# Moving one tile's row gather in eight of the groups from the Pool queue to row-by-row loads issued by the Sync engine

A Trainium2 kernel in raw Bass, reviewed for correctness before it was run.

## The reference

~~~python
import numpy as np
import jax
import jax.numpy as jnp
def _softmax(x, axis=-1):
    return jax.nn.softmax(x, axis=axis)
def _gelu(x):
    return jax.nn.gelu(x, approximate=True)
def _silu(x):
    return jax.nn.silu(x)
def _sigmoid(x):
    return jax.nn.sigmoid(x)
def _layernorm(x, axis=-1, eps=1e-05):
    m = jnp.mean(x, axis=axis, keepdims=True)
    v = jnp.var(x, axis=axis, keepdims=True)
    return (x - m) / jnp.sqrt(v + eps)
def _scatter_add(tgt, idx, src, axis=0):
    return tgt.at[idx].add(src)
def _segment_sum(src, seg, n):
    return jax.ops.segment_sum(src, seg, n)
kernel_name = 'mk_gnn_resnorm_d1_gnn_r32_e8a216'
def setup_inputs(seed: int=0):
    np.random.seed(seed)
    _w = jnp.asarray
    def _rec_inputs():
        import jax
        import jax.numpy as jnp
        _gk = jax.random.key(seed)
        x = -0.0005121 + 1.001 * jax.random.normal(jax.random.fold_in(_gk, 1), (3125, 64), jnp.float32)
        _s = jax.random.randint(jax.random.fold_in(_gk, 2), (25000,), 0, 3125, jnp.int32)
        _d = jax.random.randint(jax.random.fold_in(_gk, 3), (25000,), 0, 3125, jnp.int32)
        _loop = jnp.arange(3125, dtype=jnp.int32)
        src = jnp.concatenate([_s, _d, _loop])
        dst = jnp.concatenate([_d, _s, _loop])
        _o = jnp.argsort(dst, stable=True)
        src = src[_o]
        dst = dst[_o]
        edge_weight1 = jax.random.uniform(jax.random.fold_in(_gk, 12), (53125, 1), jnp.float32, 0.0, 0.999999)
        return (x, src, dst, edge_weight1)
    x, src, dst, edge_weight1 = _rec_inputs()
    def _L0_gnn_setup():
        import jax, jax.numpy as jnp
        import numpy as np
        N_NODES = 50000
        N_EDGES = 25000
        NODE_NF = 64
        HIDDEN_NF = 128
        def _linear_params(key, fan_in, fan_out):
            kw, kb = jax.random.split(key)
            bound = 1.0 / np.sqrt(fan_in)
            W = jax.random.uniform(kw, (fan_in, fan_out), minval=-bound, maxval=bound, dtype=jnp.float32)
            b = jax.random.uniform(kb, (fan_out,), minval=-bound, maxval=bound, dtype=jnp.float32)
            return (W, b)
        key = jax.random.key(seed)
        ks = jax.random.split(key, 8)
        h = jax.random.normal(ks[0], (N_NODES, NODE_NF), dtype=jnp.float32)
        row = jax.random.randint(ks[1], (N_EDGES,), 0, N_NODES)
        col = jax.random.randint(ks[2], (N_EDGES,), 0, N_NODES)
        dist = jax.random.uniform(ks[3], (N_EDGES, 1), dtype=jnp.float32)
        eW1, eb1 = _linear_params(ks[4], 2 * NODE_NF + 1, HIDDEN_NF)
        eW2, eb2 = _linear_params(ks[5], HIDDEN_NF, HIDDEN_NF)
        nW1, nb1 = _linear_params(ks[6], HIDDEN_NF + NODE_NF, HIDDEN_NF)
        nW2, nb2 = _linear_params(ks[7], HIDDEN_NF, NODE_NF)
        return {'h': h, 'row': row, 'col': col, 'dist': dist, 'eW1': eW1, 'eb1': eb1, 'eW2': eW2, 'eb2': eb2, 'nW1': nW1, 'nb1': nb1, 'nW2': nW2, 'nb2': nb2}
    _L0_gnn_all = _L0_gnn_setup()
    _L0_gnn_in = {k: v for k, v in _L0_gnn_all.items() if k in ('eW1', 'eb1', 'eW2', 'eb2', 'nW1', 'nb1', 'nW2', 'nb2')}
    del _L0_gnn_all
    return {'x': x, 'src': src, 'dst': dst, 'edge_weight1': edge_weight1, 'L0_gnn_eW1': _L0_gnn_in['eW1'], 'L0_gnn_eb1': _L0_gnn_in['eb1'], 'L0_gnn_eW2': _L0_gnn_in['eW2'], 'L0_gnn_eb2': _L0_gnn_in['eb2'], 'L0_gnn_nW1': _L0_gnn_in['nW1'], 'L0_gnn_nb1': _L0_gnn_in['nb1'], 'L0_gnn_nW2': _L0_gnn_in['nW2'], 'L0_gnn_nb2': _L0_gnn_in['nb2']}
def reference(x, src, dst, edge_weight1, L0_gnn_eW1, L0_gnn_eb1, L0_gnn_eW2, L0_gnn_eb2, L0_gnn_nW1, L0_gnn_nb1, L0_gnn_nW2, L0_gnn_nb2):
    import jax
    import jax.numpy as jnp
    def _L0_gnn_ref(h, row, col, dist, eW1, eb1, eW2, eb2, nW1, nb1, nW2, nb2):
        import jax, jax.numpy as jnp
        import numpy as np
        N_NODES = 50000
        N_EDGES = 25000
        NODE_NF = 64
        HIDDEN_NF = 128
        def _linear_params(key, fan_in, fan_out):
            kw, kb = jax.random.split(key)
            bound = 1.0 / np.sqrt(fan_in)
            W = jax.random.uniform(kw, (fan_in, fan_out), minval=-bound, maxval=bound, dtype=jnp.float32)
            b = jax.random.uniform(kb, (fan_out,), minval=-bound, maxval=bound, dtype=jnp.float32)
            return (W, b)
        edge_in = jnp.concatenate([h[row], h[col], dist], axis=1)
        e = jax.nn.silu(edge_in @ eW1 + eb1)
        e = jax.nn.silu(e @ eW2 + eb2)
        agg = jax.ops.segment_sum(e, row, num_segments=h.shape[0])
        node_in = jnp.concatenate([h, agg], axis=1)
        out = jax.nn.silu(node_in @ nW1 + nb1) @ nW2 + nb2
        return out
    x = _layernorm(x + _L0_gnn_ref(x, src, dst, edge_weight1, L0_gnn_eW1, L0_gnn_eb1, L0_gnn_eW2, L0_gnn_eb2, L0_gnn_nW1, L0_gnn_nb1, L0_gnn_nW2, L0_gnn_nb2), axis=-1)
    return x
_drawn_inputs = setup_inputs
def setup_inputs(seed=0):
    import zlib
    import numpy as np
    out = dict(_drawn_inputs(seed))
    spreads = {}
    factors = {'edge_weight1': 39.441, 'L0_gnn_nb1': 4.257}
    for name, (base, spread) in spreads.items():
        noise = np.random.default_rng([zlib.crc32(name.encode()), seed]).standard_normal(out[name].shape)
        drawn = base * np.exp(spread * noise) if base else spread * noise
        out[name] = jnp.asarray(drawn.astype(out[name].dtype))
    for name, factor in factors.items():
        out[name] = (out[name] * factor).astype(out[name].dtype)
    return out
~~~

## The kernel before

This version passed the check below.

Parts that the change does not touch are left out, as marked.

~~~python
from contextlib import ExitStack
import concourse.bass as bass
from concourse import mybir
F32 = mybir.dt.float32
BF16 = mybir.dt.bfloat16
I32 = mybir.dt.int32
ALU = mybir.AluOpType
ACT = mybir.ActivationFunctionType
AX = mybir.AxisListType
ENG = mybir.EngineType
NODES, NF, HID = 3125, 64, 128
EDGES = 53125
LO = 125
WIN = NODES // LO
EP = 125
ECOL = EDGES // EP
SLOT = 128
GT = 4
SPLITS = 3
EPS = 1e-5
ROUND = 1.5 * 2.0 ** 23
LOAD = [50, 30, 40, 46, 52, 52, 52, 52, 51]
CHUNKS = len(LOAD)
COL0 = [sum(LOAD[:k]) for k in range(CHUNKS)]
EVEN = [n + n % 2 for n in LOAD]
LEFT = WIN * (SLOT - 1)
# ... lines 27 to 29 left out
FULL = [full_tiles(k) for k in range(CHUNKS)]
COLS = [n + WIN for n in FULL]
SURE = [-(-(EP * sum(LOAD[:k + 1]) - LEFT) // SLOT) for k in range(CHUNKS)]
FLUSH = EDGES // SLOT
TILES = FLUSH + WIN
GROUPS = TILES // GT
TABLE = 512
CMAX, NMAX, BATCH = max(COLS), max(EVEN), 6
V = 4
HALF = WIN // 2 + 1
WSPLIT = [(0, HALF), (HALF, WIN)]
RING = 6
ENC = 8192
TAG = 1 << 29
assert sum(LOAD) == ECOL and TILES % GT == 0 and all(n % 2 == 0 for n in LOAD[:-1]) and V * CMAX <= 512
assert all(EP * COL0[k] // SLOT + FULL[k] <= TABLE for k in range(CHUNKS)) and EP * max(LOAD) + SLOT <= 8000
def chunk_of(g):
    for k in range(CHUNKS):
        if GT * (g + 1) <= SURE[k]:
# ... lines 49 to 52 left out
MATCH, SCAN, TOTAL, OFFSET, SUM, SLOTS, DEST, WINDOW, SORT, READ, CARRY, CLOSE, ENCODE, NODE_X, RESIDUAL = (
    "match", "scan", "total", "offset", "sum", "slots", "dest", "window", "sort", "read", "carry", "close", "encode",
    "node_x", "residual")
VECTOR, TENSOR = {}, {}
# ... lines 57 to 63 left out
def plan():
# ... lines 65 to 88 left out
    for k in range(4, CHUNKS):
# ... lines 90 to 99 left out
        at(VECTOR, a + 5, (SUM, k, 1))
        at(TENSOR, a + 6, (CARRY, k, 0))
        at(VECTOR, a + 6, (WINDOW, k, 0), (SLOTS, k, 0))
        steps = [21, 21, 22, 23, 23, 24, 25, 25, 26] if k == 4 else list(range(a + 6, a + 6 + len(batches(k))))
        sorts(k, *steps)
        last = steps[-1]
        at(TENSOR, last, (CLOSE, k, 0))
        at(VECTOR, last + 2, (READ, k, 0))
    for n in range(6):
        at(TENSOR, 84 + 2 * n, (NODE_X, n, 0))
    for i in range(4):
        at(VECTOR, 85 + 2 * i, (RESIDUAL, 0, i))
plan()
assert all((READ, k, 0) in sum((VECTOR.get(s, []) for s in range(SURE[k - 1] // GT - 1)), []) for k in range(1, CHUNKS))
CODED = {0: (0, COL0[1]), 1: (COL0[1], COL0[2]), 2: (COL0[2], COL0[3]), 3: (COL0[3], COL0[4]), 4: (COL0[4], ECOL)}
CODED_STEP = {3: 2, 8: 3, 10: 4}
CARRY_AT = {s: k for s, parts in TENSOR.items() for name, k, i in parts if name == CARRY}
BAT0 = [sum(len(batches(j)) for j in range(k)) for k in range(CHUNKS)]
FLUSH_GROUP = FLUSH // GT
SPANS = [(max(0, GT * n - FLUSH % GT), GT * n + GT - FLUSH % GT) for n in range(TILES // GT - FLUSH_GROUP)]
assert SPANS[-1][1] == WIN
PAIRS = [(b, min(b + 2, WIN)) for b in range(0, WIN, 2)]
PAIR_SPANS = [(a, min(a + 4, len(PAIRS))) for a in range(0, len(PAIRS), 4)]
PARTS = [(s, b, min(b + 4, WIN)) for s in range(1, SPLITS) for b in range(0, WIN, 4)]
USE_PQ = len(PAIR_SPANS)
USE_PARTS = USE_PQ + len(PAIRS)
USES = USE_PARTS + len(PARTS)
def part_use(s, b1):
    if s == 0:
        return USE_PQ + (b1 + 1) // 2 - 1
    return USE_PARTS + PARTS.index((s, (b1 - 1) // 4 * 4, b1))
OUT_SPANS = [(0, SPANS[1][1])] + SPANS[2:]
OUTS = len(OUT_SPANS)
LAST_SPLIT = [(0, 13), (13, 21), (21, WIN)]
ACT_SQUARES = (0, 1, 3)
ROWS = [(0, 112), (112, LO)]
def build(nc, x, src, dst, edge_weight, eW1, eb1, eW2, eb2, nW1, nb1, nW2, nb2, out):
    with ExitStack() as ctx:
        def sb(name, shape, dt=F32):
            return ctx.enter_context(nc.sbuf_tensor(name, shape, dt))
        def ps(name, shape, dt=F32):
            return ctx.enter_context(nc.psum_tensor(name, shape, dt))
        def sem(name):
            return ctx.enter_context(nc.semaphore(name))
        q_table = nc.dram_tensor("q_table", [NODES, HID], F32).ap()
        iota_i = sb("iota_i", [128, 512], I32)
        part_i = sb("part_i", [128, 1], I32)
        dest_i = sb("dest_i", [1, V, WIN], I32)
        iota_f = sb("iota_f", [128, 512])
        iota0_b = sb("iota0_b", [128, 128], BF16)
        iota1_b = sb("iota1_b", [128, 128], BF16)
        iota_w = sb("iota_w", [EP, WIN, 2], BF16)
        dest_c = sb("dest_c", [1, V, WIN])
        part_f = sb("part_f", [128, 1])
        four_p = sb("four_p", [128, 1])
        ident_f = sb("ident_f", [128, 128])
        ident_b = sb("ident_b", [128, 128], BF16)
        minus_b = sb("minus_b", [128, 128], BF16)
        pick_b = sb("pick_b", [SPLITS, SPLITS * SPLITS], BF16)
        before = sb("before", [128, 128])
        ones = sb("ones", [128, 128])
        ones3 = sb("ones3", [SPLITS, 128], BF16)
        w1_sb = sb("w1_sb", [2 * NF, 2, 2, HID])
# ... lines 163 to 172 left out
        x_sb = sb("x_sb", [LO, WIN * NF])
        xT = sb("xT", [2 * NF, len(PAIRS), LO])
        q_in_sb = sb("q_in_sb", [128, WIN * HID])
        q_sb = q_in_sb[0:LO, :].rearrange("p (b f) -> p b f", b=WIN)
# ... lines 177 to 186 left out
        enc_i = sb("enc_i", [EP, V - 1, ECOL], I32)
        enc_t = sb("enc_t", [EP, 2, ECOL], I32)
        load = sb("load", [EP, ECOL, V, 2], BF16)
        in_win = sb("in_win", [EP, WIN * NMAX], BF16)
        count = sb("count", [EP, WIN * NMAX], BF16)
        place = [sb(f"place{i}", [EP, WIN * (NMAX // 2)]) for i in range(2)]
        slot, tile, up, whole, delta = (sb(n, [EP, NMAX]) for n in ("slot", "tile", "up", "whole", "delta"))
        col2 = sb("col2", [EP, NMAX, 2], BF16)
        row2 = sb("row2", [EP, NMAX, 2], BF16)
# ... lines 196 to 201 left out
        upto_col = sb("upto_col", [WIN, 1])
        ge = sb("ge", [WIN, CMAX])
        queue_f = sb("queue_f", [1, CHUNKS + 1])
        queue_i = sb("queue_i", [1, CHUNKS + 1], I32)
        dest_hot = sb("dest_hot", [V * WIN, V, CMAX], BF16)
        rest = sb("rest", [128, V, WIN], BF16)
        restT = sb("restT", [V * WIN, 128], BF16)
        row_hot = sb("row_hot", [EP, 2, BATCH, SLOT], BF16)
        col_hot = sb("col_hot", [EP, 2, BATCH, CMAX], BF16)
        load_hot = sb("load_hot", [EP, 2, BATCH, V, CMAX], BF16)
        lo_i, low_i, w_i = (sb(n, [128, CMAX], I32) for n in ("lo_i", "low_i", "w_i"))
        w_rest = sb("w_rest", [128, 3, CMAX])
        lo2 = sb("lo2", [128, TABLE, 2], BF16)
        w_parts = sb("w_parts", [128, TABLE, SPLITS], BF16)
        q_index = sb("q_index", [128, TABLE], I32)
        p_at = sb("p_at", [1, TABLE], I32)
        agg_at = sb("agg_at", [1, TABLE], I32)
        q_rows = sb("q_rows", [128, RING, GT, HID])
        hot = sb("hot", [128, 3, GT, 128], BF16)
        hot32 = sb("hot32", [128, 4, GT, LO])
        hotT = sb("hotT", [128, 2, GT * 128], BF16)
        h1 = sb("h1", [128, 2, GT * 128])
        e2 = sb("e2", [128, 2, GT * 128])
        hT = sb("hT", [HID, 4, GT * LO])
        hT_first = sb("hT_first", [HID, LO])
        hid_sb = sb("hid_sb", [HID, 2, GT * LO])
        n2_sum = sb("n2_sum", [HID, 1])
        yc = x_sb[:].rearrange("p (b f) -> p b f", b=WIN)
        square = sb("square", [LO, NF])
        squared = sb("squared", [LO, GT, NF])
        stat = sb("stat", [LO, 4, WIN])
        eps_sb = sb("eps_sb", [LO, 1])
        sort_ps = [ps(f"sort_ps{i}", [128, V, 128]) for i in range(2)]
        turn_ps = ps("turn_ps", [128, 512])
        hotT_ps = turn_ps[:, 0:256].bitcast(BF16)
        restT_ps = turn_ps[0:V * WIN, 256:320].bitcast(BF16)
        flat_ps = [t[:].rearrange("p v c -> p (v c)") for t in sort_ps]
        earlier_ps = [t[0:EP, 0:WIN] for t in flat_ps]
        all_ps = [t[0:EP, 32:32 + WIN] for t in flat_ps]
        dest_ps = [t[0:V * WIN, 64:65] for t in flat_ps]
        upto_ps = [t[0:WIN, 66:67] for t in flat_ps]
        window_ps = [t[0:1, 128:256] for t in flat_ps]
        pre_ps = [ps(f"pre_ps{i}", [128, 512]) for i in range(2)]
        e_ps = [ps(f"e_ps{i}", [128, 512]) for i in range(2)]
        seg_ps = ps("seg_ps", [128, 512])
        y_banks = [e_ps[1], turn_ps, pre_ps[0], e_ps[0], turn_ps, pre_ps[0]]
        hid_banks = [flat_ps[0], flat_ps[1]] * 3 + [pre_ps[1]]
        work_ps = [pre_ps[0], pre_ps[1], e_ps[0], e_ps[1]]
        names = ("src_in src_rest_in dst_in w_landed x_in w1_in b2_in_sem w2_in nodes_in iotas_ready fills_ready zeros_ready "
                 "v_done ident_ready consts_ready agg_clear work_ready work_read wc_in "
                 "b2_ps_ready b2_copied q_stored enc_ready load_ready "
                 "totals_ready offsets_ready dest_ready dests_ready upto_ready window_ready window_read rest_ready restT_ready "
                 "to_ready hots_ready sort_mm sorted_ready index_ready sort_read w_split w_full w_parted "
                 "hot_ready w_placed hotT_ps_ready hotT_ready hot32_ready pre_ready h1_ready e_ready e2_ready seg_ready "
                 "agg_added agg_whole hx_ps_ready hx_ready x_centred hid_ps_ready hid_summed hid_ready y_ready y_read ln_var ln_squares ln_sd ln_done out_stored").split()
        (src_in, src_rest_in, dst_in, w_landed, x_in, w1_in, b2_in_sem, w2_in, nodes_in, iotas_ready, fills_ready, zeros_ready,
         v_done, ident_ready, consts_ready, agg_clear, work_ready, work_read, wc_in,
         b2_ps_ready, b2_copied, q_stored, enc_ready, load_ready,
         totals_ready, offsets_ready, dest_ready, dests_ready, upto_ready, window_ready, window_read, rest_ready, restT_ready,
         to_ready, hots_ready, sort_mm, sorted_ready, index_ready, sort_read, w_split, w_full, w_parted,
         hot_ready, w_placed, hotT_ps_ready, hotT_ready, hot32_ready, pre_ready, h1_ready, e_ready, e2_ready, seg_ready,
         agg_added, agg_whole, hx_ps_ready, hx_ready, x_centred, hid_ps_ready, hid_summed, hid_ready, y_ready, y_read, ln_var, ln_squares, ln_sd, ln_done, out_stored) = (
            sem(n) for n in names)
        rows_in = [sem(f"rows_in{i}") for i in range(RING)]
        HOTS = 1 + V
        FILLS = 7
        def table(t, t0, n, width):
            flat = t[:].rearrange("p t e -> p (t e)")
            at = slice(t0 * width, (t0 + n) * width) if isinstance(t0, int) else bass.ds(t0 * width, n * width)
            return flat[:, at].rearrange("p (t e) -> p t e", e=width)
        def windows_of(t, n):
            b0, b1 = SPANS[n]
            return t[:, 0:(b1 - b0) * LO].rearrange("p (b l) -> p b l", b=b1 - b0)
        block = ctx.enter_context(nc.Block())
        @block.sync
        def _(sp):
            def load_nodes(c0, c1, landed):
                for a, b in ROWS:
                    sp.dma_start(src_i[a:b, c0:c1], src.rearrange("(p t) -> p t", p=EP)[a:b, c0:c1]).then_inc(landed, 16)
            load_nodes(*CODED[0], src_in)
            for a, b in ROWS:
                sp.dma_start(w_in[a:b, :], edge_weight.rearrange("(p t) o -> p (t o)", p=EP)[a:b, :]).then_inc(w_landed, 16)
            for a, b in ROWS:
                sp.dma_start(dst_i[a:b, :], dst.rearrange("(p t) -> p t", p=EP)[a:b, :]).then_inc(dst_in, 16)
            load_nodes(COL0[1], ECOL, src_rest_in)
            sp.dma_start(eb1_sb[:], eb1.rearrange("(f a) -> f a", a=1)).then_inc(w2_in, 16)
            sp.dma_start(bw_in[:, 0, :], eb2.rearrange("(a f) -> a f", a=1)).then_inc(b2_in_sem, 16)
            sp.dma_start(bw_in[:, 1, :], eW1[2 * NF:2 * NF + 1, :]).then_inc(b2_in_sem, 16)
            sp.dma_start(w2_sb[:], eW2).then_inc(w2_in, 16)
            for e in range(2):
                sp.dma_start(n1x_sb[NF * e:NF * e + NF, e, :], nW1[0:NF, :]).then_inc(nodes_in, 16)
            sp.dma_start(n1a_sb[:], nW1[NF:NF + HID, :]).then_inc(nodes_in, 16)
            sp.dma_start(nb1_sb[:], nb1.rearrange("(f a) -> f a", a=1)).then_inc(nodes_in, 16)
            sp.dma_start(n2_sb[:], nW2).then_inc(nodes_in, 16)
            sp.dma_start(nb2_sb[:], nb2.rearrange("(a f) -> a f", a=1).to_broadcast([LO, NF])).then_inc(nodes_in, 16)
            q_rows_out = q_table.rearrange("(p b) f -> p b f", b=WIN)
            for n0, n1 in ((0, 7), (7, len(PAIRS))):
                sp.wait_ge(work_read, USE_PQ + n1)
                b0, b1 = PAIRS[n0][0], PAIRS[n1 - 1][1]
                for a, b in ROWS:
                    sp.dma_start(q_rows_out[a:b, b0:b1, :], q_sb[a:b, b0:b1, :]).then_inc(q_stored, 16)
            sp.wait_ge(b2_copied, SPLITS)
            sp.dma_start(p_table[LO:128].rearrange("p b s f -> p b (s f)"),
                         bw_part[:, 1].rearrange("p s f -> p (s f)").unsqueeze(1).to_broadcast([SPLITS, WIN, SPLITS * HID])) \
                .then_inc(wc_in, 16)
            for i, (b0, b1) in enumerate(LAST_SPLIT):
                sp.wait_ge(ln_done, i + 1)
                for a, b in ROWS:
                    sp.dma_start(out.rearrange("(p b) f -> p b f", b=WIN)[a:b, b0:b1, :],
                                 yc[a:b, b0:b1, :]).then_inc(out_stored, 16)
            sp.wait_ge(out_stored, 32 * len(LAST_SPLIT))
        @block.scalar
        def _(act):
            A = nc.scalar
            for a, b in ROWS:
                act.dma_start(x_sb[a:b, :], x.rearrange("(p b) f -> p (b f)", b=WIN)[a:b, :]).then_inc(x_in, 16)
            for e in range(2):
                act.dma_start(w1_sb[NF * e:NF * e + NF, :, e, :],
                              eW1[0:2 * NF, :].rearrange("(q p) f -> p q f", q=2)).then_inc(w1_in, 16)
            def clear(t):
                A.activation(t[:], ones[:, 0:1].to_broadcast([HID, NODES]), ACT.Copy, scale=0.0).then_inc(agg_clear, 1)
            act.wait_ge(fills_ready, 1)
            clear(agg[0])
            def twice(values):
                return values.unsqueeze(2).to_broadcast([EP, values.shape[1], 2])
            def high(t, a, b):
                return t[:, a:b].bitcast(BF16).rearrange("p (c e) -> p c e", e=2)[:, :, 1]
            def load_twice(v, a, b):
                t = w_in if v == 0 else enc_i[:, v - 1, :]
                A.activation(load[:, a:b, v, :], twice(high(t, a, b)), ACT.Copy).then_inc(load_ready, 1)
            def load_coded(k):
# ... lines 333 to 398 left out
            def place_weights(g):
                act.wait_ge(hot_ready, g + 1)
                if g == 0 or chunk_of(g) != chunk_of(g - 1):
                    act.wait_ge(w_parted, chunk_of(g) + 1)
                A.activation(hot[:, g % 3, :, LO:128], w_parts[:, GT * g:GT * g + GT, :], ACT.Copy).then_inc(w_placed, 1)
            def convert(g):
# ... lines 405 to 407 left out
            def turned(g):
                act.wait_ge(hotT_ps_ready, g + 1)
                if g >= 2:
                    act.wait_ge(pre_ready, g - 1)
                if g in CARRY_AT:
                    A.activation(restT[:], restT_ps, ACT.Copy).then_inc(restT_ready, 1)
                A.activation(hotT[:, g % 2, :], hotT_ps, ACT.Copy).then_inc(hotT_ready, 1)
            def silu1(m):
                act.wait_ge(pre_ready, m + 1)
                if m >= 2:
                    act.wait_ge(e_ready, m - 1)
# ... lines 419 to 424 left out
            def node_x(n):
                b0, b1 = SPANS[n]
                act.wait_ge(hx_ps_ready, n + 1)
                act.wait_ge(q_stored, 64)
                A.activation(hx[:, b0 * LO:b1 * LO], hid_banks[n][:, 0:(b1 - b0) * LO], ACT.Copy).then_inc(hx_ready, 1)
            def hidden(n):
                b0, b1 = SPANS[n]
                if n == 0:
                    act.wait_ge(nodes_in, 96)
                if n < 6:
                    act.wait_ge(hid_summed, n + 1)
                    before_silu = hid_sb[:, n % 2, :]
                else:
                    act.wait_ge(hid_ps_ready, n + 1)
                    before_silu = hid_banks[n]
                if n >= 5:
                    act.wait_ge(y_ready, n - 4)
                A.activation(hT[:, n % 4, 0:(b1 - b0) * LO] if n else hT_first[:], before_silu[:, 0:(b1 - b0) * LO], ACT.Silu,
                             bias=nb1_sb[:, 0:1]).then_inc(hid_ready, 1)
            def squares(i):
                act.wait_ge(y_read, i + 1)
                for b in range(*OUT_SPANS[i]):
                    summed = sum(OUT_SPANS[j][1] - OUT_SPANS[j][0] for j in ACT_SQUARES if j < i) + b - OUT_SPANS[i][0]
                    act.wait_ge(ln_var, summed)
                    A.activation(square[:], yc[:, b, :], ACT.Square, accum_out=stat[:, 1, b:b + 1]).then_inc(ln_var, 1)
            def deviation(i):
                b0, b1 = LAST_SPLIT[i]
                act.wait_ge(ln_var, sum(OUT_SPANS[j][1] - OUT_SPANS[j][0] for j in ACT_SQUARES if OUT_SPANS[j][1] <= b1))
                act.wait_ge(ln_squares, sum(1 for j in range(OUTS) if j not in ACT_SQUARES and OUT_SPANS[j][1] <= b1))
                A.activation(stat[:, 2, b0:b1], stat[:, 1, b0:b1], ACT.Sqrt, bias=eps_sb[:, 0:1],
                             scale=1.0 / NF).then_inc(ln_sd, 1)
            place_weights(0)
            turned(0)
# ... lines 458 to 492 left out
        def _(pool):
            P = nc.gpsimd
# ... lines 495 to 497 left out
            fills = [(ones[:], 1.0), (ones3[:], 1.0), (run_prev[:], 0.0), (carried[:], 0.0), (win_b[:, ECOL:ECOL + 1], -1.0),
                     (queue_f[:], 0.0), (eps_sb[:], EPS)]
            zeros = [(w1_sb[NF:2 * NF, :, 0, :], 0.0), (w1_sb[0:NF, :, 1, :], 0.0), (xT[NF:2 * NF, len(PAIRS) - 1, :], 0.0),
                     (n1x_sb[NF:2 * NF, 0, :], 0.0), (n1x_sb[0:NF, 1, :], 0.0)]
            P.memset(fills[0][0], 1.0).then_inc(fills_ready, 1)
            pool.wait_ge(fills_ready, 1)
            for n, (t, value) in enumerate(zeros):
                pool.wait_ge(zeros_ready, n)
                P.memset(t, value).then_inc(zeros_ready, 1)
            pool.wait_ge(zeros_ready, len(zeros))
            for n, (t, value) in enumerate(fills):
                if n:
                    pool.wait_ge(fills_ready, n)
                    P.memset(t, value).then_inc(fills_ready, 1)
            pool.wait_ge(q_stored, 64)
            for g in range(GROUPS):
                if g == 0 or chunk_of(g) != chunk_of(g - 1):
                    pool.wait_ge(index_ready, chunk_of(g) + 1)
                if g >= RING:
                    pool.wait_ge(pre_ready, g - RING + 1)
                for j in range(GT):
                    P.indirect_dma_start(
                        q_rows[:, g % RING, j, :], None, q_table,
                        bass.IndirectOffsetOnAxis(ap=q_index[:, GT * g + j:GT * g + j + 1], axis=0)
                    ).then_inc(rows_in[g % RING], 16)
        @block.tensor
        def _(pe):
            def mm(o, lhsT, rhs, start, stop, **kw):
                return nc.tensor.matmul(o, lhsT, rhs, start=start, stop=stop, **kw)
            def sort(k, i):
                c, n = COLS[k], BAT0[k] + i
                a, m = batches(k)[i]
                if i == 0:
                    pe.wait_ge(window_read, k + 1)
                pe.wait_ge(hots_ready, HOTS * n + HOTS)
                for b in range(m):
                    last = mm(sort_ps[k % 2][:, :, 0:c], row_hot[:, n % 2, b, :], load_hot[:, n % 2, b, :, 0:c],
                              a + b == 0, k == 0 and a + b == LOAD[k] - 1)
                last.then_inc(sort_mm, 1)
            def part(name, k, i):
                if name == OFFSET:
                    pe.wait_ge(totals_ready, k + 1)
                    mm(earlier_ps[k % 2], before[0:EP, 0:EP], total[:], True, True)
                    mm(all_ps[k % 2], ones[0:EP, 0:EP], total[:], True, True).then_inc(offsets_ready, 1)
                elif name == DEST:
                    pe.wait_ge(dest_ready, k + 1)
                    mm(upto_ps[k % 2], tiles_upto[0:1, :], ones[0:1, 0:1], True, True)
                    mm(dest_ps[k % 2], dest_row[:].rearrange("p v b -> p (v b)"), ones[0:1, 0:1], True, True).then_inc(dests_ready, 1)
                elif name == WINDOW:
                    pe.wait_ge(upto_ready, k + 1)
                    mm(window_ps[k % 2][:, 0:FULL[k]], ones[0:WIN - 1, 0:1], ge[0:WIN - 1, 0:FULL[k]], True, True) \
                        .then_inc(window_ready, 1)
                elif name == SORT:
# ... lines 551 to 568 left out
            for q, (b0, b1) in enumerate(PAIRS):
                n = b1 - b0
                pe.wait_ge(work_read, max(q // 4, USE_PQ + q - 4) + 1)
                mm(work_ps[(USE_PQ + q) % 4][0:LO, 0:2 * n * HID].rearrange("p (q b f) -> p q b f", q=2, b=n),
                   xT[0:n * NF, q, :], w1_sb[0:n * NF, :, 0:n, :], True, True).then_inc(work_ready, 1)
                if q == 3:
                    pe.wait_ge(consts_ready, 1)
# ... lines 576 to 597 left out
            for s in range(SPLITS):
                if s:
                    p_parts(1)
                    pe.wait_ge(b2_copied, s)
                last = mm(seg_ps[0:SPLITS, 0:2 * HID], ones[0:1, 0:SPLITS], bw_in[:].rearrange("p a f -> p (a f)"), True, s == 0)
                for t in range(s):
                    last = mm(seg_ps[0:SPLITS, 0:2 * HID], minus_b[0:SPLITS, 0:SPLITS], bw_part[:, :, t, :], False, t == s - 1)
                last.then_inc(b2_ps_ready, 1)
            sort(0, 0)
            pe.wait_ge(b2_copied, SPLITS)
            for s in range(SPLITS):
                last = mm(seg_ps[0:SPLITS, 2 * HID:3 * HID], pick_b[:, SPLITS * s:SPLITS * (s + 1)], bw_part[:, 0, s, :],
                          s == 0, s == SPLITS - 1)
            last.then_inc(b2_ps_ready, 1)
            for i in range(1, len(batches(0))):
                sort(0, i)
                if i in (1, 3, 5, 7):
                    p_parts(1)
            def turn(g):
                pe.wait_ge(w_placed, g + 1)
                if g >= 1:
                    pe.wait_ge(hotT_ready, g)
                for j in range(GT):
                    last = nc.tensor.transpose(hotT_ps[:, j * 128:(j + 1) * 128], hot[:, g % 3, j, :], ident_b[:])
                if g in CARRY_AT:
                    pe.wait_ge(rest_ready, CARRY_AT[g])
                    last = nc.tensor.transpose(restT_ps, rest[:].rearrange("p v b -> p (v b)"), ident_b[:])
                last.then_inc(hotT_ps_ready, 1)
            p_flat = p_table[:].rearrange("p b s f -> p (b s f)")
            def first_layer(m):
                if m == 0 or chunk_of(m) != chunk_of(m - 1):
                    pe.wait_ge(w_split, chunk_of(m) + 1)
                windows = nc.values_load_multi_w_load_instructions(
                    p_at[0:1, GT * m:GT * m + GT], engines=(ENG.PE,), min_val=0, max_val=(WIN - 1) * SPLITS * HID,
                    skip_runtime_bounds_check_because="a window's number is a count of 24 comparisons")[1]
                pe.wait_ge(rows_in[m % RING], 16 * GT * (m // RING + 1))
                pe.wait_ge(hotT_ready, m + 1)
                if m >= 2:
                    pe.wait_ge(h1_ready, m - 1)
                for j in range(GT):
                    o = pre_ps[m % 2][:, j * 128:(j + 1) * 128]
                    mm(o, q_rows[:, m % RING, j, :], ident_f[:], True, False, is_transpose=True)
                    for s in range(SPLITS):
                        last = mm(o, p_flat[:, bass.ds(windows[j] + s * HID, HID)],
                                  hotT[:, m % 2, j * 128:(j + 1) * 128], False, s == SPLITS - 1)
                last.then_inc(pre_ready, 1)
            def second_layer(m):
                pe.wait_ge(h1_ready, m + 1)
                if m >= 2:
                    pe.wait_ge(e2_ready, m - 1)
                mm(e_ps[m % 2][:], ones3[:], b2_rows[:].rearrange("p j f -> p (j f)"), True, False)
                for j in range(GT):
                    last = mm(e_ps[m % 2][:, j * HID:(j + 1) * HID], h1[:, m % 2, j * 128:(j + 1) * 128], w2_sb[:],
                              False, j == GT - 1)
                last.then_inc(e_ready, 1)
            def segment(m):
                pe.wait_ge(e2_ready, m + 1)
                pe.wait_ge(hot32_ready, m + 1)
                if m >= 1:
                    pe.wait_ge(agg_added, m * GT)
                for j in range(GT):
                    last = mm(seg_ps[:, j * LO:(j + 1) * LO], e2[:, m % 2, j * HID:(j + 1) * HID],
                              hot32[:, m % 4, j, :], True, True)
                last.then_inc(seg_ready, 1)
            def x_part(n, stop):
# ... lines 663 to 665 left out
                for first in firsts:
                    q0, q1 = first // 2, (b1 - 1 - first) // 2 + first // 2 + 1
                    last = mm(out[:, first - b0:b1 - b0:2, :], n1x_sb[:, first % 2, :], xT[:, q0:q1, :],
                              first == firsts[0], stop and first == firsts[-1])
                return last
            def node_x(n):
                pe.wait_ge(w_parted, CHUNKS)
                pe.wait_ge(nodes_in, 96)
                pe.wait_ge(zeros_ready, 5)
                if n >= 2:
                    pe.wait_ge(hx_ready, n - 1)
                x_part(n, True).then_inc(hx_ps_ready, 1)
            def hidden(n):
                b0, b1 = SPANS[n]
                if n < 2:
                    pe.wait_ge(hx_ready, 6)
                elif n < 6:
                    pe.wait_ge(hid_summed, n - 1)
                pe.wait_ge(agg_whole, n + 1)
                pe.wait_ge(agg_added, GT * (FLUSH_GROUP + n + 1))
                mm(hid_banks[n][:, 0:(b1 - b0) * LO], n1a_sb[:], agg[0][:, b0 * LO:b1 * LO], n < 6, True) \
                    .then_inc(hid_ps_ready, 1)
            def node_out(i):
                b0, b1 = OUT_SPANS[i]
                n = i + 1
                pe.wait_ge(hid_ready, n + 1)
                if i == 0:
                    pe.wait_ge(x_centred, 1)
                if i >= 4:
                    pe.wait_ge(y_read, i - 2)
                for b in range(b0, b1):
                    at = b - SPANS[n][0]
                    h = hT_first[:] if at < 0 else hT[:, n % 4, at * LO:(at + 1) * LO]
                    last = mm(y_banks[i][0:LO, (b - b0) * NF:(b - b0 + 1) * NF], h, n2_sb[:], True, True)
                last.then_inc(y_ready, 1)
            p_parts(3)
            part(OFFSET, 1, 0)
# ... lines 703 to 712 left out
            for m in range(GROUPS):
# ... lines 714 to 721 left out
                if m == GROUPS - 1:
                    pe.wait_ge(y_read, 1)
                second_layer(m)
                n = m - FLUSH_GROUP - 2
# ... lines 726 to 739 left out
        def _(dve):
            D = nc.vector
# ... lines 742 to 752 left out
            then(D.tensor_copy(iota_f[:], iota_i[:]))
            D.tensor_scalar(ident_f[:], iota_f[:, 0:128], part_f[:, 0:1], None, ALU.is_equal).then_inc(ident_ready, 1)
            mark(D.tensor_scalar(before[:], iota_f[:, 0:128], part_f[:, 0:1], None, ALU.is_gt))
            mark(D.tensor_copy(iota0_b[:], iota_f[:, 0:128]))
# ... lines 757 to 877 left out
            def residual(i):
# ... lines 879 to 888 left out
                else:
                    D.scalar_tensor_tensor(yc, stat[:, 3, :].unsqueeze(2).to_broadcast(wide), -1.0 / NF, yc,
                                           ALU.mult, ALU.add).then_inc(x_centred, 1)
            starts = {}
            def queue(k):
# ... lines 894 to 897 left out
                return starts.get(k, 0)
            def pairs(ap):
                return ap.rearrange("p v (a b) -> p v a b", b=2)
            def sort(k, i):
# ... lines 902 to 920 left out
            def read_sorted(k):
# ... lines 922 to 929 left out
                if k == 0:
                    dve.wait_ge(sort_mm, len(batches(0)))
                else:
                    dve.wait_ge(sorted_ready, k)
                    dve.wait_ge(w_parted, k)
                for t0, size, cols in where:
# ... lines 936 to 938 left out
                    if cols != where[-1][2]:
                        then(ins)
                ins.then_inc(index_ready, 1)
                mark(D.tensor_scalar(lo_i[:, 0:c], bits[3][:, 0:c], 16, 0xFFF, ALU.logical_shift_right, ALU.bitwise_and))
                then(D.tensor_scalar(low_i[:, 0:c], bits[2][:, 0:c], 12, 0xFFF0, ALU.logical_shift_right, ALU.bitwise_and))
# ... lines 944 to 965 left out
            def add_segments(m):
                if m <= FLUSH_GROUP:
# ... lines 968 to 971 left out
                    for j in range(GT):
                        if m * GT + j >= 2:
                            dve.wait_ge(agg_added, m * GT + j - 1)
                        o = agg[j % 2][:, bass.ds(windows[j], LO)]
                        D.tensor_tensor(o, o, seg_ps[:, j * LO:(j + 1) * LO], ALU.add).then_inc(agg_added, 1)
                else:
                    dve.wait_ge(agg_whole, m - FLUSH_GROUP + 1)
                    dve.wait_ge(seg_ready, m + 1)
                    for j in range(GT):
                        o = agg[0][:, (GT * m + j - FLUSH) * LO:(GT * m + j - FLUSH + 1) * LO]
                        D.tensor_tensor(o, o, seg_ps[:, j * LO:(j + 1) * LO], ALU.add).then_inc(agg_added, 1)
            def merge(n):
                b0, b1 = SPANS[n]
                dve.wait_ge(agg_added, GT * (FLUSH_GROUP + 1))
                o = agg[0][:, b0 * LO:b1 * LO]
                D.tensor_tensor(o, o, agg[1][:, b0 * LO:b1 * LO], ALU.add).then_inc(agg_whole, 1)
            def add_x(n):
                b0, b1 = SPANS[n]
                if n < 2:
                    dve.wait_ge(hx_ready, 6)
                else:
                    dve.wait_ge(hid_ready, n - 1)
                dve.wait_ge(hid_ps_ready, n + 1)
                D.tensor_tensor(hid_sb[:, n % 2, 0:(b1 - b0) * LO], hid_banks[n][:, 0:(b1 - b0) * LO], hx[:, b0 * LO:b1 * LO],
                                ALU.add).then_inc(hid_summed, 1)
            def add_out(i):
                b0, b1 = OUT_SPANS[i]
                w = b1 - b0
                if i == 0:
                    dve.wait_ge(x_centred, 1)
                dve.wait_ge(y_ready, i + 1)
                D.tensor_tensor(yc[:, b0:b1, :], yc[:, b0:b1, :],
                                y_banks[i][0:LO, 0:w * NF].rearrange("p (b f) -> p b f", b=w), ALU.add).then_inc(y_read, 1)
            def squares(i):
                b0, b1 = OUT_SPANS[i]
                dve.wait_ge(y_read, i + 1)
                then(D.tensor_tensor(squared[:, 0:b1 - b0, :], yc[:, b0:b1, :], yc[:, b0:b1, :], ALU.mult))
                D.tensor_reduce(stat[:, 1, b0:b1], squared[:, 0:b1 - b0, :], AX.X, ALU.add).then_inc(ln_squares, 1)
                dve.wait_ge(ln_squares, sum(1 for j in range(i + 1) if j not in ACT_SQUARES))
            def scale(i):
                b0, b1 = LAST_SPLIT[i]
                dve.wait_ge(ln_sd, i + 1)
                then(D.reciprocal(stat[:, 0, b0:b1], stat[:, 2, b0:b1]))
                D.tensor_tensor(yc[:, b0:b1, :], yc[:, b0:b1, :],
                                stat[:, 0, b0:b1].unsqueeze(2).to_broadcast([LO, b1 - b0, NF]), ALU.mult).then_inc(ln_done, 1)
            dve.wait_ge(fills_ready, FILLS)
            dve.wait_ge(src_in, 32)
# ... lines 1019 to 1063 left out
_INS = ["x", "src", "dst", "edge_weight1", "L0_gnn_eW1", "L0_gnn_eb1", "L0_gnn_eW2", "L0_gnn_eb2",
        "L0_gnn_nW1", "L0_gnn_nb1", "L0_gnn_nW2", "L0_gnn_nb2"]
def kernel(**inputs):
# ... lines 1067 to 1072 left out
    for name in _INS:
        a = _np.ascontiguousarray(inputs[name])
        arrays[f"in_{name}_dram"] = a
        args.append(nc.dram_tensor(f"in_{name}_dram", a.shape, _mybir.dt.from_np(a.dtype), kind="ExternalInput").ap())
    args.append(nc.dram_tensor("out_0_dram", (NODES, NF), _mybir.dt.float32, kind="ExternalOutput").ap())
# ... lines 1078 to 1081 left out
~~~

## The change

The change takes work off the Pool queue, which issues one indirect gather per 128-edge tile. In eight groups, the last group of each of chunks 2 to 7, group 96 of chunk 8 and one late flush group, the fourth tile is fetched by the Sync engine instead. Sync turns the tile's index column into a row through a small DRAM table, loads the indices into registers four at a time, and issues one DMA per node row into a two-deep buffer `sp_rows`. The PE reads that buffer in place of `q_rows` for that tile, and the Pool issues only three gathers in those groups.

~~~diff
--- before.py
+++ after.py
@@ -114,8 +114,10 @@
 CODED = {0: (0, COL0[1]), 1: (COL0[1], COL0[2]), 2: (COL0[2], COL0[3]), 3: (COL0[3], COL0[4]), 4: (COL0[4], ECOL)}
 CODED_STEP = {3: 2, 8: 3, 10: 4}
 CARRY_AT = {s: k for s, parts in TENSOR.items() for name, k, i in parts if name == CARRY}
 BAT0 = [sum(len(batches(j)) for j in range(k)) for k in range(CHUNKS)]
+SP_GROUPS = [22, 33, 46, 58, 71, 84, 96, 108]
+LOADS = 4
 FLUSH_GROUP = FLUSH // GT
 SPANS = [(max(0, GT * n - FLUSH % GT), GT * n + GT - FLUSH % GT) for n in range(TILES // GT - FLUSH_GROUP)]
 assert SPANS[-1][1] == WIN
 PAIRS = [(b, min(b + 2, WIN)) for b in range(0, WIN, 2)]
@@ -140,8 +142,9 @@
         def ps(name, shape, dt=F32):
             return ctx.enter_context(nc.psum_tensor(name, shape, dt))
         def sem(name):
             return ctx.enter_context(nc.semaphore(name))
+        index_table = nc.dram_tensor("index_table", [len(SP_GROUPS), 128], I32).ap()
         q_table = nc.dram_tensor("q_table", [NODES, HID], F32).ap()
         iota_i = sb("iota_i", [128, 512], I32)
         part_i = sb("part_i", [128, 1], I32)
         dest_i = sb("dest_i", [1, V, WIN], I32)
@@ -216,8 +219,10 @@
         q_index = sb("q_index", [128, TABLE], I32)
         p_at = sb("p_at", [1, TABLE], I32)
         agg_at = sb("agg_at", [1, TABLE], I32)
         q_rows = sb("q_rows", [128, RING, GT, HID])
+        sp_index = sb("sp_index", [1, 2, 128], I32)
+        sp_rows = sb("sp_rows", [128, 2, HID])
         hot = sb("hot", [128, 3, GT, 128], BF16)
         hot32 = sb("hot32", [128, 4, GT, LO])
         hotT = sb("hotT", [128, 2, GT * 128], BF16)
         h1 = sb("h1", [128, 2, GT * 128])
@@ -252,20 +257,23 @@
                  "b2_ps_ready b2_copied q_stored enc_ready load_ready "
                  "totals_ready offsets_ready dest_ready dests_ready upto_ready window_ready window_read rest_ready restT_ready "
                  "to_ready hots_ready sort_mm sorted_ready index_ready sort_read w_split w_full w_parted "
                  "hot_ready w_placed hotT_ps_ready hotT_ready hot32_ready pre_ready h1_ready e_ready e2_ready seg_ready "
-                 "agg_added agg_whole hx_ps_ready hx_ready x_centred hid_ps_ready hid_summed hid_ready y_ready y_read ln_var ln_squares ln_sd ln_done out_stored").split()
+                 "agg_added agg_whole hx_ps_ready hx_ready x_centred hid_ps_ready hid_summed hid_ready y_ready y_read ln_var ln_squares ln_sd ln_done out_stored index_out index_back").split()
         (src_in, src_rest_in, dst_in, w_landed, x_in, w1_in, b2_in_sem, w2_in, nodes_in, iotas_ready, fills_ready, zeros_ready,
          v_done, ident_ready, consts_ready, agg_clear, work_ready, work_read, wc_in,
          b2_ps_ready, b2_copied, q_stored, enc_ready, load_ready,
          totals_ready, offsets_ready, dest_ready, dests_ready, upto_ready, window_ready, window_read, rest_ready, restT_ready,
          to_ready, hots_ready, sort_mm, sorted_ready, index_ready, sort_read, w_split, w_full, w_parted,
          hot_ready, w_placed, hotT_ps_ready, hotT_ready, hot32_ready, pre_ready, h1_ready, e_ready, e2_ready, seg_ready,
-         agg_added, agg_whole, hx_ps_ready, hx_ready, x_centred, hid_ps_ready, hid_summed, hid_ready, y_ready, y_read, ln_var, ln_squares, ln_sd, ln_done, out_stored) = (
+         agg_added, agg_whole, hx_ps_ready, hx_ready, x_centred, hid_ps_ready, hid_summed, hid_ready, y_ready, y_read, ln_var, ln_squares, ln_sd, ln_done, out_stored, index_out, index_back) = (
             sem(n) for n in names)
+        sp_landed = [sem(f"sp_landed{i}") for i in range(2)]
         rows_in = [sem(f"rows_in{i}") for i in range(RING)]
         HOTS = 1 + V
         FILLS = 7
+        def tiles_of(g):
+            return GT - 1 if g in SP_GROUPS else GT
         def table(t, t0, n, width):
             flat = t[:].rearrange("p t e -> p (t e)")
             at = slice(t0 * width, (t0 + n) * width) if isinstance(t0, int) else bass.ds(t0 * width, n * width)
             return flat[:, at].rearrange("p (t e) -> p t e", e=width)
@@ -303,8 +311,24 @@
             sp.wait_ge(b2_copied, SPLITS)
             sp.dma_start(p_table[LO:128].rearrange("p b s f -> p b (s f)"),
                          bw_part[:, 1].rearrange("p s f -> p (s f)").unsqueeze(1).to_broadcast([SPLITS, WIN, SPLITS * HID])) \
                 .then_inc(wc_in, 16)
+            sp.wait_ge(q_stored, 64)
+            for i, g in enumerate(SP_GROUPS):
+                t = GT * g + GT - 1
+                sp.wait_ge(index_ready, chunk_of(g) + 1)
+                sp.dma_start(index_table[i:i + 1, :].rearrange("a p -> p a"), q_index[:, t:t + 1]).then_inc(index_out, 16)
+                sp.wait_ge(index_out, 16 * (i + 1))
+                sp.dma_start(sp_index[:, i % 2, :], index_table[i:i + 1, :]).then_inc(index_back, 16)
+                sp.wait_ge(index_back, 16 * (i + 1))
+                if i >= 2:
+                    sp.wait_ge(pre_ready, SP_GROUPS[i - 2] + 1)
+                for r in range(0, 128, LOADS):
+                    rows = nc.values_load_multi_w_load_instructions(
+                        sp_index[0:1, i % 2, r:r + LOADS], engines=(ENG.SP,), min_val=0, max_val=NODES - 1,
+                        skip_runtime_bounds_check_because="a node's number, or 0 where a tile has no edge")[1]
+                    for j in range(LOADS):
+                        sp.dma_start(sp_rows[r + j:r + j + 1, i % 2, :], q_table[bass.ds(rows[j], 1), :]).then_inc(sp_landed[i % 2], 16)
             for i, (b0, b1) in enumerate(LAST_SPLIT):
                 sp.wait_ge(ln_done, i + 1)
                 for a, b in ROWS:
                     sp.dma_start(out.rearrange("(p b) f -> p b f", b=WIN)[a:b, b0:b1, :],
@@ -514,9 +538,9 @@
                 if g == 0 or chunk_of(g) != chunk_of(g - 1):
                     pool.wait_ge(index_ready, chunk_of(g) + 1)
                 if g >= RING:
                     pool.wait_ge(pre_ready, g - RING + 1)
-                for j in range(GT):
+                for j in range(tiles_of(g)):
                     P.indirect_dma_start(
                         q_rows[:, g % RING, j, :], None, q_table,
                         bass.IndirectOffsetOnAxis(ap=q_index[:, GT * g + j:GT * g + j + 1], axis=0)
                     ).then_inc(rows_in[g % RING], 16)
@@ -629,15 +653,18 @@
                     pe.wait_ge(w_split, chunk_of(m) + 1)
                 windows = nc.values_load_multi_w_load_instructions(
                     p_at[0:1, GT * m:GT * m + GT], engines=(ENG.PE,), min_val=0, max_val=(WIN - 1) * SPLITS * HID,
                     skip_runtime_bounds_check_because="a window's number is a count of 24 comparisons")[1]
-                pe.wait_ge(rows_in[m % RING], 16 * GT * (m // RING + 1))
+                pe.wait_ge(rows_in[m % RING], 16 * sum(tiles_of(n) for n in range(m % RING, m + 1, RING)))
+                if m in SP_GROUPS:
+                    pe.wait_ge(sp_landed[SP_GROUPS.index(m) % 2], 16 * 128 * (SP_GROUPS.index(m) // 2 + 1))
                 pe.wait_ge(hotT_ready, m + 1)
                 if m >= 2:
                     pe.wait_ge(h1_ready, m - 1)
                 for j in range(GT):
                     o = pre_ps[m % 2][:, j * 128:(j + 1) * 128]
-                    mm(o, q_rows[:, m % RING, j, :], ident_f[:], True, False, is_transpose=True)
+                    rows = q_rows[:, m % RING, j, :] if j < tiles_of(m) else sp_rows[:, SP_GROUPS.index(m) % 2, :]
+                    mm(o, rows, ident_f[:], True, False, is_transpose=True)
                     for s in range(SPLITS):
                         last = mm(o, p_flat[:, bass.ds(windows[j] + s * HID, HID)],
                                   hotT[:, m % 2, j * 128:(j + 1) * 128], False, s == SPLITS - 1)
                 last.then_inc(pre_ready, 1)
~~~

## The check

The check is the build for the chip, then a run in the instruction-level simulator with its race detector on. The run must end, and the outputs must be finite and agree with the reference within bounds. The ways it can end:

A. it passes
B. a data race: two accesses to the same memory (SBUF, PSUM or DRAM) that nothing orders, a PSUM bank conflict among them
C. a semaphore race: a wait that different increments can meet, or an increment or clear that is not ordered with a wait and can change what the wait sees
D. deadlock or hang: instructions wait on each other for ever, whether the build finds the cycle, the simulator stops, or the run times out
E. NaN or inf turns up in an output or on the way
F. wrong values: finite, but they differ from the reference by more than the check allows
G. a read of memory that was never written or still holds another tile's data, or an access out of bounds
H. the build refuses the kernel: no space, an operand or instruction that the hardware rules do not allow, or a check of the builder such as low-precision accumulation
I. the chip stops the program with an error

## The review, before the run

**`rows_in` counts.** Pool issues `tiles_of(g)` gathers per group. The PE waits for `16 * sum(tiles_of(n) for n in range(m % RING, m + 1, RING))`. For m = 22 that covers groups 4, 10, 16 and 22, which is 4+4+4+3 = 15 gathers, or 240. For m = 28 it is 19 gathers, or 304. Both sides agree. The unwritten fourth slot of `q_rows` is never read, because `rows` selects `sp_rows` when `j < tiles_of(m)` is false.

**`sp_landed` and `sp_rows`.** One fill is 128 DMAs of +16, or 2048. The PE waits for `16 * 128 * (index // 2 + 1)`, at most 8192.
- Many DMAs share one semaphore, which the Trainium skill ("DMA: Bandwidth & Descriptors") shows to be unsafe when a later transfer can fill an earlier count. Here the wait is for the full total.
- Fill i+2 starts only after `sp.wait_ge(pre_ready, SP_GROUPS[i - 2] + 1)` has passed for its own index. The PE therefore passed its `sp_landed` wait and finished reading the slot first.
- The same wait closes the write-after-read on `sp_rows[:, i % 2, :]`. All 128 partitions and all 128 columns are written.

**`index_table`.** Each i has its own DRAM row. The column write completes at `index_out` 16(i+1) before the read-back is issued. Only one DMA is ever in flight on `index_out`, and likewise on `index_back`.

**`sp_index`.** The register loads follow `sp.wait_ge(index_back, 16 * (i + 1))`. The slot is rewritten two trips later, by a DMA that Sync issues after those loads. Sync program order alone protects it, but the loaded values have already been used as addresses by then.

**`q_index`.** Sync waits for `index_ready` at `chunk_of(g) + 1`, exactly as Pool does. The SURE values are 25, 54, 93, 138, 189, 239, 290, 341, 391. Group 22 ends at tile 92 ≤ 93, 33 at 136 ≤ 138, 46 at 188 ≤ 189, 58 at 236 ≤ 239, 71 at 288 ≤ 290, 84 at 340 ≤ 341 and 96 at 388 ≤ 391. Later chunks write at or beyond these bounds, so the columns are final. Group 108 reads tile 435, inside the flush range 415–439.

**`q_table`.** `sp.wait_ge(q_stored, 64)` covers all four stores. Row p·WIN+b is the node number, and `bass.ds(rows[j], 1)` selects that row. With at most 3124 plus one row, the access stays inside 3125.

**Deadlock.** Sync needs `index_ready` for the chunk that Pool also needs, and `pre_ready` of a group two fills back. The visible `READ` assertion places each chunk's read well before its first group. The `p_table` load precedes the new loop. The output stores follow it and wait on `ln_done`, which comes later than group 108 anyway.

**Shapes and types.** The index path is int32 throughout. The node rows are `[1, 128]` fp32 on both sides. The transpose operand is `[128, 128]` fp32, as before. Numerics are unchanged.

**Space.** The new tensors cost about 2 KB per partition. Adding up the visible tensors and guessing the hidden ones gives about 198 KB. The Trainium skill ("SBUF — State Buffer") gives about 208 KiB usable, so it should fit. About 77 semaphores are used.

**Least trust.** The builder side of the Sync loop deserves the least trust. It makes 256 register-load calls and 1024 register-addressed DMAs, and the column store uses `rearrange("a p -> p a")`, whose last dimension has stride 128 and count 1. The PE already makes 110 four-value load calls with derived offsets, so registers are evidently recycled. The `eb1` load is already a DMA of one 4-byte element per partition. Neither pattern looks refusable.

Chances: A 83%, B 4%, C 2%, D 2%, E 1%, F 1%, G 1%, H 5%, I 1%.

Forecast: A

## The result

The version passed the check. It also gave the right result on a Trainium2 chip.

## An earlier try

An earlier version of this change failed with a semaphore race:

~~~text
SemaphoreRace: PE (I-13720) waits for semaphore $169 sp_landed >= 2048, which can be met by SP (I-97) (incremented it to 16), SP (I-102) (incremented it to 32), SP (I-107) (incremented it to 48), SP (I-112) (incremented it to 64), SP (I-126) (incremented it to 80), SP (I-131) (incremented it to 96), SP (I-136) (incremented it to 112), SP (I-141) (incremented it to 128), SP (I-155) (incremented it to 144), SP (I-160) (incremented it to 160), SP (I-165) (incremented it to 176), SP (I-170) (incremented it to 192), SP (I-184) (incremented it to 208), SP (I-189) (incremented it to 224), SP (I-194) (incremented it to 240), SP (I-199) (incremented it to 256), SP (I-213) (incremented it to 272), SP (I-218) (incremented it to 288), SP (I-223) (incremented it to 304), SP (I-228) (incremented it to 320), SP (I-242) (incremented it to 336), SP (I-247) (incremented it to 352), SP (I-252) (incremented it to 368), SP (I-257) (incremented it to 384), SP (I-271) (incremented it to 400), SP (I-276) (incremented it to 416), SP (I-281) (incremented it to 432), SP (I-286) (incremented it to 448), SP (I-300) (incremented it to 464), SP (I-305) (incremented it to 480), SP (I-310) (incremented it to 496), SP (I-315) (incremented it to 512), SP (I-329) (incremented it to 528), SP (I-334) (incremented it  [cut]
~~~

From that version to this one:

~~~diff
--- before.py
+++ after.py
@@ -252,27 +252,28 @@
         y_banks = [e_ps[1], turn_ps, pre_ps[0], e_ps[0], turn_ps, pre_ps[0]]
         hid_banks = [flat_ps[0], flat_ps[1]] * 3 + [pre_ps[1]]
         work_ps = [pre_ps[0], pre_ps[1], e_ps[0], e_ps[1]]
         names = ("src_in src_rest_in dst_in w_landed x_in w1_in b2_in_sem w2_in nodes_in iotas_ready fills_ready zeros_ready "
                  "v_done ident_ready consts_ready agg_clear work_ready work_read wc_in "
                  "b2_ps_ready b2_copied q_stored enc_ready load_ready "
                  "totals_ready offsets_ready dest_ready dests_ready upto_ready window_ready window_read rest_ready restT_ready "
                  "to_ready hots_ready sort_mm sorted_ready index_ready sort_read w_split w_full w_parted "
                  "hot_ready w_placed hotT_ps_ready hotT_ready hot32_ready pre_ready h1_ready e_ready e2_ready seg_ready "
-                 "agg_added agg_whole hx_ps_ready hx_ready x_centred hid_ps_ready hid_summed hid_ready y_ready y_read ln_var ln_squares ln_sd ln_done out_stored index_out index_back sp_landed").split()
+                 "agg_added agg_whole hx_ps_ready hx_ready x_centred hid_ps_ready hid_summed hid_ready y_ready y_read ln_var ln_squares ln_sd ln_done out_stored index_out index_back").split()
         (src_in, src_rest_in, dst_in, w_landed, x_in, w1_in, b2_in_sem, w2_in, nodes_in, iotas_ready, fills_ready, zeros_ready,
          v_done, ident_ready, consts_ready, agg_clear, work_ready, work_read, wc_in,
          b2_ps_ready, b2_copied, q_stored, enc_ready, load_ready,
          totals_ready, offsets_ready, dest_ready, dests_ready, upto_ready, window_ready, window_read, rest_ready, restT_ready,
          to_ready, hots_ready, sort_mm, sorted_ready, index_ready, sort_read, w_split, w_full, w_parted,
          hot_ready, w_placed, hotT_ps_ready, hotT_ready, hot32_ready, pre_ready, h1_ready, e_ready, e2_ready, seg_ready,
-         agg_added, agg_whole, hx_ps_ready, hx_ready, x_centred, hid_ps_ready, hid_summed, hid_ready, y_ready, y_read, ln_var, ln_squares, ln_sd, ln_done, out_stored, index_out, index_back, sp_landed) = (
+         agg_added, agg_whole, hx_ps_ready, hx_ready, x_centred, hid_ps_ready, hid_summed, hid_ready, y_ready, y_read, ln_var, ln_squares, ln_sd, ln_done, out_stored, index_out, index_back) = (
             sem(n) for n in names)
+        sp_landed = [sem(f"sp_landed{i}") for i in range(2)]
         rows_in = [sem(f"rows_in{i}") for i in range(RING)]
         HOTS = 1 + V
         FILLS = 7
         def tiles_of(g):
             return GT - 1 if g in SP_GROUPS else GT
         def table(t, t0, n, width):
             flat = t[:].rearrange("p t e -> p (t e)")
             at = slice(t0 * width, (t0 + n) * width) if isinstance(t0, int) else bass.ds(t0 * width, n * width)
             return flat[:, at].rearrange("p (t e) -> p t e", e=width)
@@ -320,19 +321,19 @@
                 sp.dma_start(sp_index[:, i % 2, :], index_table[i:i + 1, :]).then_inc(index_back, 16)
                 sp.wait_ge(index_back, 16 * (i + 1))
                 if i >= 2:
                     sp.wait_ge(pre_ready, SP_GROUPS[i - 2] + 1)
                 for r in range(0, 128, LOADS):
                     rows = nc.values_load_multi_w_load_instructions(
                         sp_index[0:1, i % 2, r:r + LOADS], engines=(ENG.SP,), min_val=0, max_val=NODES - 1,
                         skip_runtime_bounds_check_because="a node's number, or 0 where a tile has no edge")[1]
                     for j in range(LOADS):
-                        sp.dma_start(sp_rows[r + j:r + j + 1, i % 2, :], q_table[bass.ds(rows[j], 1), :]).then_inc(sp_landed, 16)
+                        sp.dma_start(sp_rows[r + j:r + j + 1, i % 2, :], q_table[bass.ds(rows[j], 1), :]).then_inc(sp_landed[i % 2], 16)
             for i, (b0, b1) in enumerate(LAST_SPLIT):
                 sp.wait_ge(ln_done, i + 1)
                 for a, b in ROWS:
                     sp.dma_start(out.rearrange("(p b) f -> p b f", b=WIN)[a:b, b0:b1, :],
                                  yc[a:b, b0:b1, :]).then_inc(out_stored, 16)
             sp.wait_ge(out_stored, 32 * len(LAST_SPLIT))
         @block.scalar
         def _(act):
             A = nc.scalar
@@ -649,19 +650,19 @@
             p_flat = p_table[:].rearrange("p b s f -> p (b s f)")
             def first_layer(m):
                 if m == 0 or chunk_of(m) != chunk_of(m - 1):
                     pe.wait_ge(w_split, chunk_of(m) + 1)
                 windows = nc.values_load_multi_w_load_instructions(
                     p_at[0:1, GT * m:GT * m + GT], engines=(ENG.PE,), min_val=0, max_val=(WIN - 1) * SPLITS * HID,
                     skip_runtime_bounds_check_because="a window's number is a count of 24 comparisons")[1]
                 pe.wait_ge(rows_in[m % RING], 16 * sum(tiles_of(n) for n in range(m % RING, m + 1, RING)))
                 if m in SP_GROUPS:
-                    pe.wait_ge(sp_landed, 16 * 128 * (SP_GROUPS.index(m) + 1))
+                    pe.wait_ge(sp_landed[SP_GROUPS.index(m) % 2], 16 * 128 * (SP_GROUPS.index(m) // 2 + 1))
                 pe.wait_ge(hotT_ready, m + 1)
                 if m >= 2:
                     pe.wait_ge(h1_ready, m - 1)
                 for j in range(GT):
                     o = pre_ps[m % 2][:, j * 128:(j + 1) * 128]
                     rows = q_rows[:, m % RING, j, :] if j < tiles_of(m) else sp_rows[:, SP_GROUPS.index(m) % 2, :]
                     mm(o, rows, ident_f[:], True, False, is_transpose=True)
                     for s in range(SPLITS):
                         last = mm(o, p_flat[:, bass.ds(windows[j] + s * HID, HID)],
~~~

## Which parts matter

Each of these was run through the same check:

- the change without its part at lines 307 to 518 (from `for i, (b0, b1) in enumerate(LAST_SPLIT):`) of the kernel before: failed with a semaphore race ("SemaphoreRace: PE (I-6272) waits for semaphore $175 rows_in4 >= 240, which can be met by Pool (I-2258) (incremented it to 208), Pool (I-2261) (incremented it to 224), Pool (I-2264) (incremented it to 240) and also by Pool (I-2261) (incremented it to 224), Pool (I-2264) (incremented it to 240), Pool (I-2267) (incremented it to 256): on hardware the wait may pass after either.")
- the change without its part at lines 633 to 639 (from `pe.wait_ge(rows_in[m % RING], 16 * GT * (m // RING + 1))`) of the kernel before: deadlocked ("DeadlockException: Deadlock detected! / simulate(): machine quiescent with 5 timeline(s) still parked — deadlock: /   core 0 I-13719: parked on SemWait { wait: SyncWait { sync_type: semaphore, id: 175, ant_name: Some("rows_in4"), wait_mode: sem_ge_imm, wait_value: Some(256), wait_reg: None }, receive_overhead_ns: 12 }")

## Why

The version holds because each wait on `sp_landed` and `rows_in` asks for a total that only one set of increments can reach. Together with the `pre_ready` wait, that orders each fill of `sp_rows` against its reader.

**`sp_landed`.** One fill is 128 loads of +16, or 2048. Only fills from the third on wait for `pre_ready`: `if i >= 2:` and then `sp.wait_ge(pre_ready, SP_GROUPS[i - 2] + 1)`. The second fill (group 33) may therefore start before the PE has passed group 22's wait.

The earlier try put all fills on one semaphore. Its wait for 2048 is group 22's, since `16 * 128 * (SP_GROUPS.index(m) + 1)` gives 2048 only for index 0. Row loads of the second fill raised the same semaphore and were not ordered after that wait. The tool reported `SemaphoreRace` on that wait. Its list is cut before any other set of increments appears, so the other set is read from the code.

The present version uses `sp_landed[i % 2]`. Slot 0 serves groups 22, 46, 71 and 96, and slot 1 serves 33, 58, 84 and 108. Each has waits of 2048, 4096, 6144 and 8192. The next fill on a slot starts only when `pre_ready` shows that the PE finished the group two fills back, so it had already passed that slot's wait. At every wait the full total is all that can have been issued on that semaphore.

**`sp_rows` reuse.** The same `pre_ready` wait keeps a refill from overwriting rows the PE still transposes. Both this and the semaphore argument rest on it (a version without it was not run).

**`rows_in`.** For m = 22 the PE sums groups 4, 10, 16 and 22: 4+4+4+3 = 15 gathers, or 240. Two runs show what happens if the sides disagree:

- With the part at lines 307 to 518 left out, Pool issues four gathers in group 22 and `rows_in4` can reach 256. Three of that group's four gathers suffice for 240, and the tool reported that race.
- With the part at lines 633 to 639 left out, the PE waits for `16 * GT * (22 // RING + 1)` = 256. In code order, that wait stands before group 22's matmuls, which raise `pre_ready` to 23. Pool's next gathers on `rows_in4` are in group 28, behind `pool.wait_ge(pre_ready, g - RING + 1)`, which is 23. The PE waits for Pool's gathers of group 28, and Pool cannot pass its wait until the PE finishes group 22. The dump shows the `rows_in4` wait for 256. Pool's place is counted from the code.

**The index path.** Sync waits for `index_ready` of the group's chunk before it stores the column. It waits for `index_out` at 16(i+1) before the read-back and for `index_back` before the register loads. Removing any of these would let a stage read early (not run). Reuse of `sp_index` rests on Sync's program order, and the race detector accepted it.

**What the evidence does not settle.** The first left-out part holds both the new Sync loop and Pool's shorter loop, and its race came first. No run removes the Sync loop alone, which would leave the `sp_landed` waits unfed (not run). The second left-out part also drops the `sp_landed` wait and the choice of `sp_rows`, whose effects were not reached. Nothing shown says whether the change is faster.

## On a chip

A simulator pass leaves open when the row loads of a fill really complete. The Trainium skill's "DMA: Bandwidth & Descriptors" says that only the full increment means a transfer has landed, and the per-slot totals in the code respect that. The result reports a right answer on a Trainium2 chip, but nothing shown says how many runs or timings that covers.

## The review in hindsight

The forecast was right. The deciding step was "Fill i+2 starts only after `sp.wait_ge(pre_ready, SP_GROUPS[i - 2] + 1)` has passed for its own index", taken with the full-total wait of 2048 per fill. The earlier try had that `pre_ready` wait and 2048 per fill too; what it lacked was a separate semaphore per slot. The `rows_in` count of 15 gathers, or 240, for m = 22 is also the number in the tool message of one left-out run.

One weakness remains. The review did not say that the loads of fill i+1 may start before the PE has passed its wait for fill i, so it did not show why two semaphores are needed rather than one. The wait on `SP_GROUPS[i - 2]`, two fills back, shows this directly.

It gave least trust to the builder side of the Sync loop, with H at 5% and C at 2%. Of the failures shown, all of other versions, two are semaphore races and one is a deadlock over a count, and none is a builder refusal.

## What to carry to other kernels

When a buffer has two slots that may be filled at once, give each slot its own completion semaphore. Then check that the consumer waits for the full total of the fill, and that the next fill of a slot waits until the consumer has finished reading that slot, and so has passed the previous wait on that semaphore. When some trips of a loop issue fewer transfers, sum the real count per semaphore on the waiting side: here a wait that was too low was reported as a race, and one that was too high deadlocked against the ring's reuse wait.
